# A change to a kernel

A Trainium2 kernel in raw Bass. Each change is traced through the code before it is run; then its result is given, and at the end why.

## The inputs

The reference program's inputs, by name, type and shape:

~~~text
x: float32 [6250, 64]
src: int32 [200000]
dst: int32 [200000]
edge_attr_32: float32 [200000, 32]
L0_gnn_W_int: float32 [160, 64]
L0_gnn_b_int: float32 [64]
L0_gnn_g_int: float32 [64]
L0_gnn_be_int: float32 [64]
L0_gnn_W_upd: float32 [160, 64]
L0_gnn_b_upd: float32 [64]
L0_gnn_g_upd: float32 [64]
L0_gnn_be_upd: float32 [64]
L0_gnn_g_bn: float32 [64]
L0_gnn_be_bn: float32 [64]
L1_gnn_w_l: float32 [64, 64]
L1_gnn_w_r: float32 [64, 64]
L1_gnn_b: float32 [64]
L2_gnn_nb_W: float32 [3, 64, 64]
L2_gnn_nb_b: float32 [3, 64]
L2_gnn_self_W: float32 [3, 64, 64]
L2_gnn_self_b: float32 [3, 64]
L2_gnn_att1_W: float32 [3, 128, 64]
L2_gnn_att1_b: float32 [3, 64]
L2_gnn_att2_W: float32 [3, 64, 1]
L2_gnn_att2_b: float32 [3, 1]
L3_gnn_W1: float32 [96, 64]
L3_gnn_b1: float32 [64]
L3_gnn_W2: float32 [64, 64]
L3_gnn_b2: float32 [64]
L3_gnn_gamma: float32 [64]
L3_gnn_beta: float32 [64]
~~~

## The kernel

This version passes the check below. Parts that the changes do not touch are left out, as marked.

~~~python
import concourse.bass as bass
from concourse import mybir
from contextlib import ExitStack
import numpy as np
fp32 = mybir.dt.float32
i32 = mybir.dt.int32
bf16 = mybir.dt.bfloat16
fp8 = mybir.dt.float8e4
ALU = mybir.AluOpType
ACT = mybir.ActivationFunctionType
AX = mybir.AxisListType
P = 128
N = 6250
F = 64
# ... lines 15 to 26 left out
C = 7
# ... lines 28 to 30 left out
IT = NBT
BATCH = C
KIT = IT // 4
KQ = IT // 12
QUADS = IT // 4
# ... lines 36 to 46 left out
    def __init__(self, eng, sem, per_step=0, k=None, before=0):
        self.eng, self.sem, self.n = eng, sem, before
        self.base = 0 if k is None else k * per_step
        self.last = before + per_step
# ... lines 51 to 56 left out
    def then(self, ins):
        self.mark(ins).wait()
# ... lines 59 to 62 left out
def b2(ap, n):
    return ap.unsqueeze(1).to_broadcast([ap.shape[0], n, ap.shape[1]])
# ... lines 65 to 69 left out
    def sem(self, name):
        self.sems.append(self.nc.alloc_semaphore(name=name))
        return self.sems[-1]
# ... lines 73 to 91 left out
        last = nc.tensor.matmul(flat[:, c:min(c + 512, flat.shape[1])], m.zeros_b[:, 0:P], m.zeros_b[:, 0:min(512, flat.shape[1] - c)],
                                start=first, stop=not first)
# ... lines 94 to 96 left out
class Staged:
    def __init__(self, nc, eng, table, parts, now, staged):
        self.nc, self.blocks, self.parts, self.now, self.staged = nc, Blocks(nc, eng, table), parts, now, staged
    def copy(self, it, i):
        blocks = self.blocks.of(it, i)
        self.nc.scalar.copy(self.now[:, i, :, :], self.parts[:, bass.ds(blocks[0], 1), :, :].rearrange("p a q f -> p (a q) f")).then_inc(self.staged, 1)
# ... lines 103 to 110 left out
def each4(eng, step, first=0, o=None, per=0):
    for it in range(first):
# ... lines 113 to 122 left out
    for it in range(first + rounds * 4, IT):
        step(it, it % 4, it // 4, it + 1 < IT, o)
def each12(eng, step, first=0, o=None, per=0):
    for it in range(first):
# ... lines 127 to 130 left out
        order = None if o is None else Order(eng, o.sem, per, k, start)
# ... lines 132 to 136 left out
    for it in range(first + rounds * 12, IT):
        step(it, it // 4 % 3, it % 4, it // 12, it + 1 < IT, o)
def look_ahead(it, n):
    return not isinstance(it, int) or it + n < IT
# ... lines 141 to 185 left out
def weight_loads(m, a):
    loads = []
    for i, n in enumerate(("int", "upd")):
        W, cols = a[f"W_{n}"], slice(i * F, (i + 1) * F)
# ... lines 190 to 199 left out
        for cols, n in ((slice(0, F), "nb"), (slice(F, 2 * F), "self")):
# ... lines 201 to 209 left out
def stage_count(nc, m, a):
    ROWS = 20
    STEPS = EC // HT
    with Stage(nc) as ctx:
        def sem(n):
            return ctx.sem(f"count_{n}")
        def sb(n, s, d=fp32):
            return ctx.enter_context(nc.sbuf_tensor(f"count_{n}", s, d))
        def ps(n):
            return ctx.enter_context(nc.psum_tensor(f"count_{n}", [P, 512], fp32))
        made, loaded, cleared, flat, zeroed = (sem(n) for n in ("made", "loaded", "cleared", "flat", "zeroed"))
        order, hot, counted, chunked, before_done, turned, turned_s, total, batched, tabled, gate = (sem(n) for n in (
            "order", "hot", "counted", "chunked", "before_done", "turned", "turned_s", "total", "batched", "tabled", "gate"))
# ... lines 223 to 345 left out
def stage_place(nc, m, a):
# ... lines 347 to 350 left out
    with ctx:
        def sem(n):
            return ctx.sem(f"place_{n}")
        def sb(n, s, d=fp32):
            return ctx.enter_context(nc.sbuf_tensor(f"place_{n}", s, d))
        rec = sb("rec", [P, 2, 16, RW])
        index = sb("index", [P, 2, 16], i32)
# ... lines 358 to 373 left out
        blanked, hot, counted, turned, ran, same_done, ranked, found, picked, placed, order, gate = (sem(n) for n in (
            "blanked", "hot", "counted", "turned", "ran", "same", "ranked", "found", "picked", "placed", "order", "gate"))
        features = a["e"].rearrange("(p c) f -> p c f", c=EC)
        with nc.Block() as block:
# ... lines 378 to 448 left out
            def _(dve):
# ... lines 450 to 484 left out
                with dve.Fori(0, PAIRS // 2) as k:
                    s = Order(dve, order, 2 * (2 * 3 + SMALL), k, o.n)
                    for j in range(2):
# ... lines 488 to 490 left out
                        at, part, batch, edge, chunk, there, t_part, t_batch = (x[:] for x in ints)
# ... lines 492 to 533 left out
    ctx, (order, var_sem, std_sem) = stage(nc, [f"{name}_{s}" for s in ("order", "var", "std")])
# ... lines 535 to 547 left out
def stage_turn(nc, m, name, x, turned, w=F):
# ... lines 549 to 603 left out
    ctx, (order,) = stage(nc, [f"{name}_order"])
# ... lines 605 to 609 left out
    ctx, (order, ready, whole, rest, mid, low) = stage(nc, [f"{name}_{n}" for n in ("order", "ready", "whole", "rest", "mid", "low")])
# ... lines 611 to 691 left out
def stage_attention(nc, m, l, turned, row_part3, col_part3):
# ... lines 693 to 696 left out
    with ctx:
        hidden_ps = [ctx.enter_context(nc.psum_tensor(f"att{l}_hid{j}", [P, 2, 512], fp32)) for j in range(2)]
        out_ps = [ctx.enter_context(nc.psum_tensor(f"att{l}_out{j}", [P, 8, 2 * F], fp32)) for j in range(2)]
        hidden = ctx.enter_context(nc.sbuf_tensor(f"att{l}_hidden", [P, 2, STEP * P], fp32))
        row_part = ctx.enter_context(nc.sbuf_tensor(f"att{l}_row", [P, 2, STEP, F], fp32))
        col_part = ctx.enter_context(nc.sbuf_tensor(f"att{l}_col", [P, 2, STEP, F], fp32))
        with nc.Block() as block:
            @block.tensor
            def _(pe):
                def first(k):
# ... lines 707 to 773 left out
    ctx, (order, summed, var_sem, std_sem) = stage(nc, ["gn_order", "gn_summed", "gn_var", "gn_std"])
# ... lines 775 to 804 left out
    ctx, (order, d_sem, mean_sem, var_sem, std_sem, neg_sem, log_sem, a_order) = stage(nc, ["co_" + s for s in (
        "order", "diff", "mean", "var", "std", "neg", "log", "act_order")])
# ... lines 807 to 851 left out
def stage_conv_spread(nc, m, src3):
    W = 2 * F
    ctx = Stage(nc)
    with ctx:
        def sem(n):
            return ctx.sem(f"cs_{n}")
        def sem4(n):
            return [sem(f"{n}{i}") for i in range(4)]
        def sb(n, s, d=fp32):
            return ctx.enter_context(nc.sbuf_tensor(f"cs_{n}", s, d))
# ... lines 862 to 864 left out
        turned = sb("turned", [P, 4, BATCH, P], fp8)
        now = sb("now", [P, 4, 3, W], bf16)
# ... lines 867 to 869 left out
        index = sb("index", [P, 4, 1], i32)
# ... lines 871 to 873 left out
        came, hot_stored, turned_stored, scattered = sem4("came"), sem4("hot_stored"), sem4("turned_stored"), sem4("scattered")
        hot, parted, copied, turn, turned_s, spread, taken_a, taken_v, order, gate = (sem(n) for n in (
# ... lines 876 to 882 left out
                def step(it, i, k, more, s):
                    sp.wait_ge(hot, it + 1)
                    sp.dma_start(m.hot_s[:, bass.ds(it, 1), :], as_words(onehot[:, i, :, :])).then_inc(hot_stored[i], 16)
                    sp.wait_ge(turned_s, it + 1)
                    sp.dma_start(m.turned_s[:, bass.ds(it, 1), :], as_words(turned[:, i, :, :])).then_inc(turned_stored[i], 16)
                    sp.dma_start(m.e_turned[:, bass.ds(it, 1), :], as_words(e_turned[:, i, :, :])).then_inc(turned_stored[i], 16)
                    if isinstance(it, int):
                        return
                    sp.wait_ge(taken_v, it + 3)
                    load(it + 4, i)
# ... lines 893 to 900 left out
                def step(it, i, k, more, s):
                    pool.wait_ge(taken_a, it + 3)
                    pool.wait_ge(taken_v, it + 3)
                    pool.sem_inc(gate, 1)
                    nc.gpsimd.indirect_dma_start(rows_d, bass.IndirectOffsetOnAxis(index[:, i, :], 0),
                                                 u[:, i, :], None).then_inc(scattered[i], 16)
# ... lines 907 to 960 left out
                def step(it, i, k, more, s):
                    if look_ahead(it, 2):
                        copy_e(it + 2, (i + 2) % 4, k + (i + 2) // 4)
                    if more:
                        turn_out(it + 1, (i + 1) % 4, k + (i + 1) // 4)
                    act.wait_ge(spread, it + 1)
                    if not isinstance(it, int) or it > 3:
                        act.wait_ge(scattered[i], k * 16)
                    act.sem_inc(gate, 1)
                    nc.scalar.copy(u[:, i, SPLIT * W:C * W].rearrange("p (t f) -> p t f", f=W), u_ps[i % 2][:, SPLIT:C, :]).then_inc(taken_a, 1)
                    if look_ahead(it, 4):
                        table.copy(it + 4, i)
# ... lines 973 to 1010 left out
def stage_conv_stats(nc, m, dst3, sum_acc, square_acc):
    W = 2 * F
    ctx = Stage(nc)
    with ctx:
        def sem(n):
            return ctx.sem(f"ct_{n}")
        def sem4(n):
            return [sem(f"{n}{i}") for i in range(4)]
        def sb(n, s, d=fp32):
            return ctx.enter_context(nc.sbuf_tensor(f"ct_{n}", s, d))
# ... lines 1021 to 1024 left out
        turned = sb("turned", [P, 4, BATCH, P], fp8)
        now = sb("now", [P, 4, 3, W], bf16)
# ... lines 1027 to 1029 left out
        came, hot_stored, turned_stored = sem4("came"), sem4("hot_stored"), sem4("turned_stored")
        hot, turn, turned_s, spread, valued, squared, added, summed, gate = (sem(n) for n in (
            "hot", "turn", "turned_s", "spread", "valued", "squared", "added", "summed", "gate"))
        with nc.Block() as block:
# ... lines 1034 to 1037 left out
                def step(it, i, k, more, s):
                    sp.wait_ge(hot, it + 1)
                    sp.dma_start(m.hot_d[:, bass.ds(it, 1), :], as_words(onehot[:, i, :, :])).then_inc(hot_stored[i], 16)
                    sp.wait_ge(turned_s, it + 1)
                    sp.dma_start(m.turned_d[:, bass.ds(it, 1), :], as_words(turned[:, i, :, :])).then_inc(turned_stored[i], 16)
                    if isinstance(it, int):
                        return
                    sp.wait_ge(squared, it + 3)
                    load(it + 4, i)
# ... lines 1047 to 1053 left out
            def _(dve):
# ... lines 1055 to 1071 left out
                def step(it, i, k, more, s):
# ... lines 1073 to 1083 left out
                    nc.vector.tensor_tensor(sum_acc[:], sum_acc[:], v[:, i % 2, :, :], ALU.add).then_inc(summed, 1)
# ... lines 1085 to 1089 left out
            def _(act):
# ... lines 1091 to 1094 left out
                def turn_out(it, i, k):
# ... lines 1096 to 1098 left out
                    nc.scalar.copy(turned[:, i, :, :], turn_ps[:], saturate=False).then_inc(turned_s, 1)
                def step(it, i, k, more, s):
                    if more:
                        turn_out(it + 1, (i + 1) % 4, k + (i + 1) // 4)
                    act.wait_ge(valued, it + 3)
                    act.wait_ge(added, it + 2)
                    act.sem_inc(gate, 1)
                    nc.scalar.copy(m.map_d[:, bass.ds(it, 1)], u[:, i, C * W + C:UW])
                    nc.scalar.square(square[:, i % 2, :, :], v[:, i % 2, :, :]).then_inc(squared, 1)
                    if look_ahead(it, 4):
                        table.copy(it + 4, i)
# ... lines 1110 to 1123 left out
                def step(it, i, k, more, s):
                    if more:
                        turn_in(it + 1, (i + 1) % 4)
                    pe.wait_ge(turned_s, it + 1)
                    pe.wait_ge(valued, it + 1)
                    pe.wait_ge(staged, it + 1)
                    pe.sem_inc(gate, 1)
                    for t in range(BATCH):
                        for n in range(3):
                            last = nc.tensor.matmul(v_ps[i % 2][:, t, :], turned[:, i, t, :], now[:, i, n, :],
                                                    start=n == 0, stop=n == 2)
                    last.then_inc(spread, 1)
                turn_in(0, 0)
                each4(pe, step)
def stage_conv_messages(nc, m, dst3, scale, acc):
    W = 2 * F
    ctx = Stage(nc)
    with ctx:
        def sem(n):
            return ctx.sem(f"cm_{n}")
        def sb(n, s, d=fp32):
            return ctx.enter_context(nc.sbuf_tensor(f"cm_{n}", s, d))
# ... lines 1146 to 1149 left out
        turned = sb("turned", [P, 4, BATCH, P], fp8)
        now = sb("now", [P, 4, 3, W], bf16)
# ... lines 1152 to 1156 left out
        scaled, spread, valued, gated, near, damped, softened, opened, weighed, summed, added, order, gate = (sem(n) for n in (
            "scaled", "spread", "valued", "gated", "near", "damped", "softened", "opened", "weighed", "summed", "added", "order", "gate"))
        hot_d = m.hot_d.bitcast(bf16)
        with nc.Block() as block:
# ... lines 1161 to 1168 left out
                def step(it, s, i, k, more, _):
                    if look_ahead(it, 12):
                        sp.wait_ge(spread, it + 9)
                        load_turned(it + 12, i)
                    if look_ahead(it, 12):
                        sp.wait_ge(weighed, it + 3)
                        load(it + 12, s * 4 + i)
# ... lines 1176 to 1185 left out
            def _(pool):
# ... lines 1187 to 1189 left out
                def step(it, i, k, more, s):
                    if look_ahead(it, 4):
                        pool.wait_ge(summed, it + 3)
                        load_hot(it + 4, i)
# ... lines 1194 to 1197 left out
            def _(pe):
# ... lines 1199 to 1208 left out
                def step(it, s, i, k, more, _):
                    if look_ahead(it, 9):
                        spread_in(it + 9, (i + 1) % 4, k * 3 + s + 2 + (i + 1) // 4)
                    pe.wait_ge(hot_came[i], (k * 3 + s) * 16 + 16)
                    pe.wait_ge(weighed, it + 3)
                    pe.wait_ge(added, it + 1)
                    pe.sem_inc(gate, 1)
                    for t in range(BATCH):
                        last = nc.tensor.matmul(sums[i % 2][:, 0, :], onehot[:, i, t, :], message[:, i % 2, t, :],
                                                start=t % C == 0, stop=t % C == C - 1)
                    last.then_inc(summed, 1)
# ... lines 1220 to 1223 left out
            def _(act):
                stager = Staged(nc, act, m.table_d, dst3, now, staged)
# ... lines 1226 to 1246 left out
                def step(it, s, i, k, more, _):
                    group = k * 3 + s + 1
                    if look_ahead(it, 12):
                        stage_blocks(it + 12, i)
                    if i == 0 and look_ahead(it, 4):
                        fold(it + 4, (s + 1) % 3)
                    if i == 1 and look_ahead(it, 3):
                        damp(group, (s + 1) % 3)
                    if i == 2 and look_ahead(it, 2):
                        soften(group, (s + 1) % 3)
                    if i == 3 and look_ahead(it, 5):
                        close(it + 5, (s + 2) % 3)
# ... lines 1259 to 1271 left out
            def _(dve):
# ... lines 1273 to 1276 left out
                dve.sem_inc(summed, 2)
                o.mark(nc.vector.memset(acc, 0.0))
                dve.sem_inc(added, 2)
                def rescale(it, n, round):
                    dve.wait_ge(u_came[n], round * 16 + 16)
                    dve.sem_inc(gate, 1)
                    nc.vector.tensor_tensor(v[:, n, :, :], v[:, n, :, :], b2(scale[:], BATCH), ALU.mult).then_inc(scaled, 1)
# ... lines 1284 to 1288 left out
                def open_up(it, s, i, k):
# ... lines 1290 to 1292 left out
                    nc.vector.scalar_tensor_tensor(out=v[:, n, :, F:W], in0=v[:, n, :, F:W], scalar=0.0,
                                                   in1=log[:, s, i, :, :], op0=ALU.max, op1=ALU.add).then_inc(opened, 1)
                def weigh(it, s, i, k):
                    dve.wait_ge(opened, it + 1)
                    dve.wait_ge(gated, k * 3 + s + 1)
                    dve.wait_ge(summed, it + 1)
                    dve.sem_inc(gate, 1)
                    n = s * 4 + i
                    nc.vector.tensor_tensor(message[:, i % 2, :, :], v[:, n, :, 0:F], v[:, n, :, F:W], ALU.mult).then_inc(weighed, 1)
                def collect(it, i, s):
                    blocks = table.of(it, i)
                    dve.wait_ge(summed, it + 3)
                    dve.wait_ge(added, it + 2)
# ... lines 1306 to 1308 left out
                    nc.vector.tensor_tensor(to, to, sums[i % 2][:, 0, :], ALU.add).then_inc(added, 1)
# ... lines 1310 to 1328 left out
def stage_spread(nc, m, name, turned_dram, table, parts, out):
    ctx = Stage(nc)
    with ctx:
        def sem(n):
            return ctx.sem(f"{name}_{n}")
        def sb(n, s, d=fp32):
            return ctx.enter_context(nc.sbuf_tensor(f"{name}_{n}", s, d))
        turned = sb("turned", [P, 3, 4, BATCH, P], fp8)
        rows = sb("rows", [P, 3, 4, BATCH, F])
        now = sb("now", [P, 4, 3, F], bf16)
        staged = sem("staged")
        rows_ps = [ctx.enter_context(nc.psum_tensor(f"{name}_rows_ps{i}", [P, 8, F], fp32))[:, 0:BATCH, :] for i in range(4)]
        came, written = [sem(f"came{s}") for s in range(3)], [sem(f"written{s}") for s in range(3)]
        spread, taken, gate = (sem(n) for n in ("spread", "taken", "gate"))
        with nc.Block() as block:
            @block.sync
            def _(sp):
                def load(quad, s):
                    sp.dma_start(turned[:, s, :, :, :].rearrange("p i t n -> p (i t n)").bitcast(fp32).rearrange("p (b w) -> p b w", b=4),
                                 turned_dram[:, bass.ds(quad * 4, 4), :]).then_inc(came[s], 16)
                def step(it, s, i, k, more, _):
                    if i == 3:
                        sp.wait_ge(taken, it + 5)
                        sp.dma_start(out[:, bass.ds((k * 3 + s) * 4, 4), :],
                                     rows[:, s, :, :, :].rearrange("p i (b c) f -> p (i b) (c f)", c=C)).then_inc(written[s], 16)
                    if i == 3 and look_ahead(it, 12):
                        sp.wait_ge(spread, it + 1)
                        load(k * 3 + s + 3, s)
                for s in range(3):
                    load(s, s)
                each12(sp, step)
# ... lines 1360 to 1362 left out
            def _(pe):
                def step(it, s, i, k, more, _):
                    if i == 0:
                        pe.wait_ge(came[s], k * 16 + 16)
                    pe.wait_ge(taken, it + 1)
                    pe.wait_ge(staged, it + 1)
                    pe.sem_inc(gate, 1)
                    for t in range(BATCH):
                        for n in range(3):
                            last = nc.tensor.matmul(rows_ps[i][:, t, :], turned[:, s, i, t, :], now[:, i, n, :],
                                                    start=n == 0, stop=n == 2)
                    last.then_inc(spread, 1)
                each12(pe, step)
            @block.scalar
            def _(act):
                act.sem_inc(taken, 4)
                stager = Staged(nc, act, table, parts, now, staged)
                for i in range(4):
                    stager.copy(i, i)
                def step(it, s, i, k, more, _):
                    act.wait_ge(spread, it + 1)
                    if i == 0 and (not isinstance(it, int) or it > 11):
                        act.wait_ge(written[s], k * 16)
                    act.sem_inc(gate, 1)
                    nc.scalar.copy(rows[:, s, i, :, :], rows_ps[i][:]).then_inc(taken, 1)
                    if look_ahead(it, 4):
                        stager.copy(it + 4, i)
                each12(act, step, first=12)
def stage_mlp_spread(nc, m, parts):
    ctx = Stage(nc)
    with ctx:
        def sem(n):
            return ctx.sem(f"ms_{n}")
        def sb(n, s, d=fp32):
            return ctx.enter_context(nc.sbuf_tensor(f"ms_{n}", s, d))
        turned = sb("turned", [P, 3, 4, BATCH, P], fp8)
        e_turned = sb("e_turned", [P, 3, 4, BATCH, P], bf16)
        rows = sb("rows", [P, 3, 4, BATCH, F])
        now = sb("now", [P, 4, 3, F], bf16)
        staged = sem("staged")
        rows_ps = [ctx.enter_context(nc.psum_tensor(f"ms_rows_ps{i}", [P, 8, F], fp32))[:, 0:BATCH, :] for i in range(4)]
        came, e_came, written = [sem(f"came{s}") for s in range(3)], [sem(f"e_came{s}") for s in range(3)], [sem(f"written{s}") for s in range(3)]
        spread, taken, gate = (sem(n) for n in ("spread", "taken", "gate"))
        with nc.Block() as block:
            @block.sync
            def _(sp):
                def load(quad, s):
                    sp.dma_start(turned[:, s, :, :, :].rearrange("p i t n -> p (i t n)").bitcast(fp32).rearrange("p (b w) -> p b w", b=4),
                                 m.turned_s[:, bass.ds(quad * 4, 4), :]).then_inc(came[s], 16)
                    sp.dma_start(quad_words(e_turned[:, s, :, :, :]), m.e_turned[:, bass.ds(quad * 4, 4), :]).then_inc(e_came[s], 16)
                def step(it, s, i, k, more, _):
                    if i == 3:
                        sp.wait_ge(taken, it + 5)
                        sp.dma_start(m.cols_all[:, bass.ds((k * 3 + s) * 4, 4), :],
                                     rows[:, s, :, :, :].rearrange("p i (b c) f -> p (i b) (c f)", c=C)).then_inc(written[s], 16)
                        if look_ahead(it, 12):
                            sp.wait_ge(spread, it + 1)
                            load(k * 3 + s + 3, s)
                for s in range(3):
                    load(s, s)
                each12(sp, step)
# ... lines 1424 to 1426 left out
            def _(pe):
                def step(it, s, i, k, more, _):
                    if i == 0:
                        pe.wait_ge(came[s], k * 16 + 16)
# ... lines 1431 to 1435 left out
                    for t in range(BATCH):
# ... lines 1437 to 1439 left out
                        for n in range(3):
                            last = nc.tensor.matmul(at, turned[:, s, i, t, :], now[:, i, n, :],
                                                    start=False, stop=n == 2)
                    last.then_inc(spread, 1)
                each12(pe, step)
            @block.scalar
            def _(act):
                act.sem_inc(taken, 4)
                stager = Staged(nc, act, m.table_s, parts, now, staged)
                for i in range(4):
                    stager.copy(i, i)
                def step(it, s, i, k, more, _):
                    act.wait_ge(spread, it + 1)
                    if i == 0 and (not isinstance(it, int) or it > 11):
                        act.wait_ge(written[s], k * 16)
                    act.sem_inc(gate, 1)
                    nc.scalar.activation(rows[:, s, i, :, :], rows_ps[i][:], ACT.Relu).then_inc(taken, 1)
                    if look_ahead(it, 4):
                        stager.copy(it + 4, i)
                each12(act, step, first=12)
def stage_sum(nc, m, name, acc, degree):
    ctx = Stage(nc)
    with ctx:
        def sem(n):
            return ctx.sem(f"{name}_{n}")
        def sb(n, s, d=fp32):
            return ctx.enter_context(nc.sbuf_tensor(f"{name}_{n}", s, d))
# ... lines 1467 to 1469 left out
        index = sb("index", [P, 12, 1], i32)
        sums = ctx.enter_context(nc.psum_tensor(f"{name}_sums_ps", [P, 56, F], fp32))
        degrees = ctx.enter_context(nc.psum_tensor(f"{name}_degrees_ps", [P, 512], fp32))[:, 0:NB].unsqueeze(2)
        came, rows_came = [sem(f"came{s}") for s in range(3)], [sem(f"rows_came{n}") for n in range(12)]
        indexed, halved, parted, summed, added, order, gate = (sem(n) for n in ("indexed", "halved", "parted", "summed", "added", "order", "gate"))
        table_rows = m.cols_all.rearrange("p n w -> (p n) w")
        with nc.Block() as block:
            @block.sync
            def _(sp):
                def load(quad, s):
                    sp.dma_start(onehot[:, s, :, :, :].rearrange("p i t n -> p (i t n)").bitcast(fp32).rearrange("p (b w) -> p b w", b=4),
                                 m.hot_d[:, bass.ds(quad * 4, 4), :]).then_inc(came[s], 16)
                def step(it, s, i, k, more, _):
                    if i == 3 and look_ahead(it, 12):
                        sp.wait_ge(summed, it + 5)
                        load(k * 3 + s + 3, s)
                for s in range(3):
                    load(s, s)
                each12(sp, step)
            @block.scalar
            def _(act):
                def next_index(it, n):
                    nc.scalar.copy(index[:, n, :], m.map_d[:, bass.ds(it, 1)]).then_inc(indexed, 1)
                def step(it, s, i, k, more, _):
                    if look_ahead(it, 8):
                        act.wait_ge(summed, it + 1)
                        act.sem_inc(gate, 1)
                        next_index(it + 8, (s * 4 + i + 8) % 12)
                for n in range(8):
                    next_index(n, n)
                each12(act, step)
            @block.gpsimd
            def _(pool):
                def step(it, s, i, k, more, _):
                    pool.wait_ge(indexed, it + 1)
                    pool.sem_inc(gate, 1)
                    nc.gpsimd.indirect_dma_start(rows[:, s * 4 + i, :], None, table_rows,
                                                 bass.IndirectOffsetOnAxis(index[:, s * 4 + i, :], 0)).then_inc(rows_came[s * 4 + i], 16)
                each12(pool, step)
            @block.vector
            def _(dve):
                o = Order(dve, order)
                def halve(it, s, i, k):
                    dve.wait_ge(rows_came[s * 4 + i], k * 16 + 16)
                    dve.wait_ge(summed, it + 1)
# ... lines 1515 to 1519 left out
                def step(it, s, i, k, more, order):
                    halve(it, s, i, k)
                dve.sem_inc(summed, 4)
                each12(dve, step)
                dve.wait_ge(summed, IT + 5)
                nc.vector.tensor_copy(acc[:, :, 0:F], sums[:, 0:NB, :])
                if degree:
                    nc.vector.tensor_copy(acc[:, :, F:F + 1], degrees)
            @block.tensor
            def _(pe):
                table = Blocks(nc, pe, m.table_d)
                add_zeros(nc, m, sums[:], True)
                if degree:
                    add_zeros(nc, m, degrees, True)
                def step(it, s, i, k, more, _):
                    if i == 0:
                        pe.wait_ge(came[s], k * 16 + 16)
                    pe.wait_ge(parted, it + 1)
                    blocks = table.of(it, i)
                    pe.sem_inc(gate, 1)
                    for t in range(BATCH):
                        at = slice(t * F, (t + 1) * F)
                        for part in (rows[:, s * 4 + i, at], low[:, i, 0, at], low[:, i, 1, at]):
                            last = nc.tensor.matmul(block_of(sums, blocks[0]), onehot[:, s, i, t, :],
                                                    upper(part), start=False, stop=False)
                        if degree:
                            last = nc.tensor.matmul(block_of(degrees, blocks[0]), onehot[:, s, i, t, :], m.ones_b[:],
                                                    start=False, stop=False)
                    last.then_inc(summed, 1)
                each12(pe, step)
                if degree:
                    add_zeros(nc, m, degrees, False)
                add_zeros(nc, m, sums[:], False).then_inc(summed, 1)
def stage_masks(nc, m, l, row_part3, mask, rowsum):
    name = f"mask{l}"
    ctx = Stage(nc)
    with ctx:
        def sem(n):
            return ctx.sem(f"{name}_{n}")
        def sb(n, s, d=fp32):
            return ctx.enter_context(nc.sbuf_tensor(f"{name}_{n}", s, d))
        turned = sb("turned", [P, 3, 4, BATCH, P], fp8)
        onehot = sb("onehot", [P, 3, 4, BATCH, P], bf16)
        cols = sb("cols", [P, 12, C * F])
        index = sb("index", [P, 12, 1], i32)
        hidden = sb("hidden", [P, 2, BATCH, F])
        logit = sb("logit", [P, 3, 4 * BATCH])
        mask_now = sb("mask_now", [P, 4 * BATCH])
        now = sb("now", [P, 4, 3, F], bf16)
        staged = sem("staged")
        mask3 = sb("mask3", [P, 3, 4 * BATCH, 3], bf16)
        first = sb("first", [P, 1])
        part_ps = [ctx.enter_context(nc.psum_tensor(f"{name}_part_ps{j}", [P, 8, F], fp32))[:, 0:BATCH, :] for j in range(4)]
# ... lines 1573 to 1580 stand in the diff
            def _(sp):
                def load(quad, s):
                    sp.dma_start(turned[:, s, :, :, :].rearrange("p i t n -> p (i t n)").bitcast(fp32).rearrange("p (b w) -> p b w", b=4),
                                 m.turned_s[:, bass.ds(quad * 4, 4), :]).then_inc(came[s], 16)
                def load_hot(quad, s):
                    sp.dma_start(onehot[:, s, :, :, :].rearrange("p i t n -> p (i t n)").bitcast(fp32).rearrange("p (b w) -> p b w", b=4),
                                 m.hot_s[:, bass.ds(quad * 4, 4), :]).then_inc(hot_came[s], 16)
                def step(it, s, i, k, more, _):
                    if i == 3 and look_ahead(it, 12):
                        sp.wait_ge(part, it + 1)
                        load(k * 3 + s + 3, s)
                        sp.wait_ge(summed, k * 3 + s + 1)
                        load_hot(k * 3 + s + 3, s)
                for s in range(3):
                    load(s, s)
                    load_hot(s, s)
                each12(sp, step)
# ... lines 1598 to 1631 stand in the diff
                quads = Blocks(nc, pe, m.table_s)
                add_zeros(nc, m, sums, True)
                def collect(quad, s, k):
                    pe.wait_ge(hot_came[s], k * 16 + 16)
                    pe.wait_ge(masked, quad + 1)
                    pe.sem_inc(gate, 1)
                    for h in range(4):
                        blocks = quads.of(quad * 4 + h, h)
                        for t in range(BATCH):
# ... lines 1641 to 1665 stand in the diff
                    dve.wait_ge(opened, quad + 1)
                    dve.sem_inc(gate, 1)
                    order.then(nc.vector.tensor_scalar(mask_now[:], logit[:, s, :], ZETA - GAMMA, GAMMA, ALU.mult, ALU.add))
                    order.then(nc.vector.tensor_scalar(mask_now[:], mask_now[:], 0.0, 1.0, ALU.max, ALU.min))
# ... lines 1670 to 1689 stand in the diff
def stage_hop(nc, m, name, mask, acc):
    ctx = Stage(nc)
    with ctx:
        def sem(n):
            return ctx.sem(f"{name}_{n}")
        def sb(n, s, d=fp32):
            return ctx.enter_context(nc.sbuf_tensor(f"{name}_{n}", s, d))
        onehot = sb("onehot", [P, 3, 4, BATCH, P], bf16)
        x = sb("x", [P, 12, BATCH, F])
        index = sb("index", [P, 12, 1], i32)
        parts = sb("parts", [P, 4, 3, BATCH * F])
        sums = ctx.enter_context(nc.psum_tensor(f"{name}_sums_ps", [P, 56, F], fp32))
        came, arrived = [sem(f"came{s}") for s in range(3)], [sem(f"arrived{n}") for n in range(12)]
        indexed, weighted, halved, parted, summed, added, order, gate = (sem(n) for n in (
            "indexed", "weighted", "halved", "parted", "summed", "added", "order", "gate"))
        table = m.cols_all.rearrange("p n w -> (p n) w")
        with nc.Block() as block:
            @block.sync
            def _(sp):
                def load(quad, s):
                    sp.dma_start(onehot[:, s, :, :, :].rearrange("p i t n -> p (i t n)").bitcast(fp32).rearrange("p (b w) -> p b w", b=4),
                                 m.hot_s[:, bass.ds(quad * 4, 4), :]).then_inc(came[s], 16)
                def step(it, s, i, k, more, _):
                    if i == 3 and look_ahead(it, 12):
                        sp.wait_ge(summed, it + 5)
                        load(k * 3 + s + 3, s)
                for s in range(3):
                    load(s, s)
                each12(sp, step)
            @block.gpsimd
            def _(pool):
                def step(it, s, i, k, more, _):
                    pool.wait_ge(indexed, it + 1)
                    pool.sem_inc(gate, 1)
                    nc.gpsimd.indirect_dma_start(x[:, s * 4 + i, :, :].rearrange("p c f -> p (c f)"), None, table,
                                                 bass.IndirectOffsetOnAxis(index[:, s * 4 + i, :], 0)).then_inc(arrived[s * 4 + i], 16)
                each12(pool, step)
            @block.scalar
            def _(act):
                def next_index(it, n):
                    nc.scalar.copy(index[:, n, :], m.map[:, bass.ds(it, 1)]).then_inc(indexed, 1)
                def step(it, s, i, k, more, _):
                    act.wait_ge(arrived[s * 4 + i], k * 16 + 16)
                    act.wait_ge(summed, it + 1)
                    act.sem_inc(gate, 1)
                    if look_ahead(it, 8):
                        next_index(it + 8, (s * 4 + i + 8) % 12)
                    for t in range(BATCH):
                        last = nc.scalar.activation(parts[:, i, 0, t * F:(t + 1) * F], x[:, s * 4 + i, t, :], ACT.Copy,
                                                    scale=mask[:, bass.ds(it * BATCH + t, 1)])
                    last.then_inc(weighted, 1)
                act.sem_inc(summed, 4)
                for n in range(8):
                    next_index(n, n)
                each12(act, step)
            @block.vector
            def _(dve):
# ... lines 1747 to 1755 left out
                def step(it, s, i, k, more, order):
                    split(it, i)
                each12(dve, step)
                dve.wait_ge(summed, IT + 5)
                nc.vector.tensor_copy(acc, sums[:, 0:NB, :])
            @block.tensor
            def _(pe):
                blocks_s = Blocks(nc, pe, m.table_s)
                add_zeros(nc, m, sums[:], True)
                def step(it, s, i, k, more, _):
                    if i == 0:
                        pe.wait_ge(came[s], k * 16 + 16)
                    pe.wait_ge(parted, it + 1)
                    blocks = blocks_s.of(it, i)
                    pe.sem_inc(gate, 1)
                    for t in range(BATCH):
                        for q in range(3):
                            last = nc.tensor.matmul(block_of(sums, blocks[0]), onehot[:, s, i, t, :],
                                                    upper(parts[:, i, q, t * F:(t + 1) * F]), start=False, stop=False)
                    last.then_inc(summed, 1)
                each12(pe, step)
                add_zeros(nc, m, sums[:], False).then_inc(summed, 1)
def build(nc, a, out):
    m = Net()
    top = ExitStack()
    with top:
        def sb(n, s, d=fp32, ctx=top):
            return ctx.enter_context(nc.sbuf_tensor(n, s, d))
# ... lines 1784 to 1795 left out
        m.att2, m.att2_b = sb("att2", [P, LAYERS, F]), sb("att2_b", [P, LAYERS])
        m.gain, m.shift = sb("gain", [P, 2 * F]), sb("shift", [P, 2 * F])
        m.g_bn, m.be_bn, m.gamma3, m.beta3 = (sb(n, [P, F]) for n in ("g_bn", "be_bn", "gamma3", "beta3"))
        m.map, m.map_d = sb("map", [P, NBT], i32), sb("map_d", [P, NBT], i32)
# ... lines 1800 to 1808 left out
            m.before, m.after = sb("before", [P, P], ctx=sort), sb("after", [P, P], ctx=sort)
# ... lines 1810 to 1820 left out
        with ExitStack() as conv:
            scale, shift = sb("bn_scale", [P, 2 * F], ctx=conv), sb("bn_shift", [P, 2 * F], ctx=conv)
            node3 = sb("node3", [P, NB, 3, 2 * F], bf16, conv)
            with ExitStack() as kept:
# ... lines 1825 to 1837 left out
                def normed(o):
                    o.then(nc.vector.tensor_tensor(part_dst[:], part_dst[:], b2(scale[:], NB), ALU.mult))
                    o.then(nc.vector.tensor_tensor(part_dst[:], part_dst[:], b2(shift[:], NB), ALU.add))
# ... lines 1841 to 1851 left out
        def mean(o):
            o.then(nc.vector.tensor_scalar(inverse[:], m.acc[:, :, F], 1.0, None, ALU.max))
            o.then(nc.vector.reciprocal(inverse[:], inverse[:]))
            o.then(nc.vector.tensor_tensor(m.out[:], m.acc[:, :, 0:F], b3(inverse[:], F), ALU.mult))
# ... lines 1856 to 1862 left out
        with ExitStack() as hops:
# ... lines 1864 to 1869 left out
            for l in range(LAYERS):
# ... lines 1871 to 1879 left out
                def after(o):
                    o.then(nc.vector.tensor_tensor(m.H[:], m.H[:], b3(inv_root[:], F), ALU.mult))
# ... lines 1882 to 1900 left out
def stage_degree(nc, m, l, rowsum, inv_root, x, scaled3):
    ctx, (order, rooted, ready, made, whole, rest, mid) = stage(nc, [f"deg{l}_{s}" for s in (
        "order", "rooted", "ready", "made", "whole", "rest", "mid")])
    with ctx:
        scaled = ctx.enter_context(nc.sbuf_tensor(f"deg{l}_scaled", [P, NB, F], fp32))
        with nc.Block() as block:
            @block.vector
            def _(dve):
# ... lines 1909 to 1914 left out
                for k in range(NB // STEP):
                    at = slice(k * STEP, (k + 1) * STEP)
                    nc.vector.tensor_tensor(scaled[:, at, :], x[:, at, :], b3(inv_root[:, at], F), ALU.mult).then_inc(made, 1)
# ... lines 1918 to 1929 left out
            def _(act):
                act.wait_ge(ready, 1)
                nc.scalar.activation(inv_root[:], inv_root[:], ACT.Sqrt).then_inc(rooted, 1)
                def middle(k):
                    at = slice(k * STEP, (k + 1) * STEP)
                    act.wait_ge(rest, k + 1)
                    nc.scalar.copy(scaled3[:, at, 1, :], scaled[:, at, :]).then_inc(mid, 1)
                for k in range(NB // STEP):
                    at = slice(k * STEP, (k + 1) * STEP)
                    act.wait_ge(made, k + 1)
                    nc.scalar.copy(scaled3[:, at, 0, :], scaled[:, at, :]).then_inc(whole, 1)
# ... lines 1941 to 1944 left out
    ctx, (order, var_sem, std_sem, ready, stored) = stage(nc, ["ln_" + s for s in ("order", "var", "std", "ready", "stored")])
# ... lines 1946 to 1989 left out
~~~

## The check

Each version is built for the chip and then run in the instruction-level simulator with its race detector on. The run must end, and the outputs must be finite and agree with the reference within bounds. A version can fail by a data race, a semaphore race, a deadlock, NaN or inf, wrong values, a read of memory that it has not written, or a refusal by the build. The simulator fills memory that was never written with NaN and refuses most reads of bytes that still belong to an earlier tile.

## Change 1, to the kernel above

~~~diff
--- before.py
+++ after.py
@@ -1573,8 +1573,8 @@
         sums = ctx.enter_context(nc.psum_tensor(f"{name}_sums_ps", [P, 512], fp32))[:, 0:3 * NB].rearrange("p (b c) -> p b c", c=3)
         came, hot_came = [sem(f"came{s}") for s in range(3)], [sem(f"hot_came{s}") for s in range(3)]
         arrived = [sem(f"arrived{n}") for n in range(12)]
-        indexed, part, hid, logits, opened, masked, summed, added, order, gate = (sem(n) for n in (
-            "indexed", "part", "hid", "logits", "opened", "masked", "summed", "added", "order", "gate"))
+        indexed, part, copied, hid, logits, opened, masked, summed, added, order, gate = (sem(n) for n in (
+            "indexed", "part", "copied", "hid", "logits", "opened", "masked", "summed", "added", "order", "gate"))
         table = m.cols_all.rearrange("p n w -> (p n) w")
         with nc.Block() as block:
             @block.sync
@@ -1598,34 +1598,37 @@
             @block.gpsimd
             def _(pool):
                 def step(it, s, i, k, more, _):
-                    pool.wait_ge(indexed, it + 1)
+                    pool.wait_ge(copied, it + 5)
                     pool.sem_inc(gate, 1)
                     nc.gpsimd.indirect_dma_start(cols[:, s * 4 + i, :], None, table,
-                                                 bass.IndirectOffsetOnAxis(index[:, s * 4 + i, :], 0)).then_inc(arrived[s * 4 + i], 16)
+                                                 bass.IndirectOffsetOnAxis(index[:, s * 4 + i, :], 0),
+                                                 compute_op=ALU.add).then_inc(arrived[s * 4 + i], 16)
                 each12(pool, step)
             @block.scalar
             def _(act):
-                def next_index(it, n):
-                    nc.scalar.copy(index[:, n, :], m.map[:, bass.ds(it, 1)]).then_inc(indexed, 1)
+                def lay(it, n):
+                    act.wait_ge(part, it + 1)
+                    act.sem_inc(gate, 1)
+                    nc.scalar.copy(index[:, n, :], m.map[:, bass.ds(it, 1)])
+                    nc.scalar.copy(cols[:, n, :].rearrange("p (c f) -> p c f", f=F), part_ps[n % 4][:]).then_inc(copied, 1)
                 def step(it, s, i, k, more, _):
                     if look_ahead(it, 8):
                         act.wait_ge(hid, it + 1)
                         act.sem_inc(gate, 1)
-                        next_index(it + 8, (s * 4 + i + 8) % 12)
-                    if look_ahead(it, 4):
-                        act.wait_ge(part, it + 1)
-                        act.sem_inc(gate, 1)
-                        stager.copy(it + 4, i)
+                        lay(it + 8, (s * 4 + i + 8) % 12)
+                    if look_ahead(it, 12):
+                        stager.copy(it + 12, i)
                     if i == 3:
                         act.wait_ge(logits, it + 3)
                         act.sem_inc(gate, 1)
                         nc.scalar.activation(logit[:, s, :], logit[:, s, :], ACT.Sigmoid, bias=m.att2_b[:, l:l + 1]).then_inc(opened, 1)
                 nc.scalar.activation(first[:], m.att2_b[:, l:l + 1], ACT.Sigmoid)
                 stager = Staged(nc, act, m.table_s, row_part3, now, staged)
-                for n in range(8):
-                    next_index(n, n)
                 for i in range(4):
                     stager.copy(i, i)
+                for n in range(8):
+                    lay(n, n)
+                    stager.copy(n + 4, n % 4)
                 each12(act, step)
             @block.tensor
             def _(pe):
@@ -1641,25 +1644,32 @@
                             last = nc.tensor.matmul(block_of(sums, blocks[0]), onehot[:, s, h, t, :], mask3[:, s, h * BATCH + t, :],
                                                     start=False, stop=False)
                     last.then_inc(summed, 1)
-                def step(it, s, i, k, more, _):
+                def look_up(it, n, k):
+                    if n % 4 == 0:
+                        pe.wait_ge(came[n // 4], k * 16 + 16)
                     pe.wait_ge(staged, it + 1)
-                    if i == 0:
-                        pe.wait_ge(came[s], k * 16 + 16)
-                    pe.wait_ge(hid, it + 1)
+                    pe.wait_ge(copied, it + 1)
                     pe.sem_inc(gate, 1)
                     for t in range(BATCH):
-                        for n in range(3):
-                            last = nc.tensor.matmul(part_ps[i][:, t, :], turned[:, s, i, t, :], now[:, i, n, :],
-                                                    start=n == 0, stop=n == 2)
+                        for q in range(3):
+                            last = nc.tensor.matmul(part_ps[n % 4][:, t, :], turned[:, n // 4, n % 4, t, :], now[:, n % 4, q, :],
+                                                    start=q == 0, stop=q == 2)
                     last.then_inc(part, 1)
+                def step(it, s, i, k, more, _):
+                    n = s * 4 + i + 8
+                    if look_ahead(it, 8):
+                        look_up(it + 8, n % 12, k + n // 12)
                     if i == 3 and (not isinstance(it, int) or it > 3):
                         collect(k * 3 + s - 1, (s - 1) % 3, k + (s - 1) // 3)
+                for n in range(8):
+                    look_up(n, n, 0)
                 each12(pe, step, first=4)
                 collect(QUADS - 1, 2, KQ - 1)
                 add_zeros(nc, m, sums, False).then_inc(summed, 1)
             @block.vector
             def _(dve):
                 o = Order(dve, order)
+                dve.sem_inc(copied, 4)
                 dve.sem_inc(hid, 4)
                 dve.sem_inc(logits, 2)
                 def weigh(quad, s, k, order):
@@ -1670,20 +1680,19 @@
                     nc.vector.tensor_copy(mask[:, bass.ds(quad * 4 * BATCH, 4 * BATCH)], mask_now[:])
                     split3(nc, order, mask_now[:], [mask3[:, s, :, n] for n in range(3)]).then_inc(masked, 1)
                 def step(it, s, i, k, more, order):
-                    dve.wait_ge(part, it + 1)
-                    dve.wait_ge(arrived[s * 4 + i], k * 16 + 16)
+                    n = s * 4 + i
+                    dve.wait_ge(arrived[n], k * 16 + 16)
                     dve.wait_ge(logits, it + 1)
                     dve.sem_inc(gate, 1)
                     j = i % 2
-                    nc.vector.tensor_tensor(hidden[:, j, :, :], part_ps[i][:], cols[:, s * 4 + i, :].rearrange("p (c f) -> p c f", f=F),
-                                            ALU.add).then_inc(hid, 1)
+                    nc.vector.scalar_tensor_tensor(out=hidden[:, j, :, :], in0=cols[:, n, :].rearrange("p (c f) -> p c f", f=F), scalar=0.0,
+                                                   in1=b2(m.att2[:, l, :], BATCH), op0=ALU.max, op1=ALU.mult).then_inc(hid, 1)
                     dve.wait_ge(hid, it + 5)
-                    order.then(nc.vector.scalar_tensor_tensor(out=hidden[:, j, :, :], in0=hidden[:, j, :, :], scalar=0.0,
-                                                              in1=b2(m.att2[:, l, :], BATCH), op0=ALU.max, op1=ALU.mult))
+                    dve.sem_inc(gate, 1)
                     nc.vector.tensor_reduce(logit[:, s, i * BATCH:(i + 1) * BATCH], hidden[:, j, :, :], AX.X, ALU.add).then_inc(logits, 1)
                     if i == 1 and (not isinstance(it, int) or it > 3):
                         weigh(k * 3 + s - 1, (s - 1) % 3, k, order)
-                each12(dve, step, first=4, o=o, per=12 + 3 * 5)
+                each12(dve, step, first=4, o=o, per=3 * 5)
                 weigh(QUADS - 1, 2, KQ - 1, o)
                 dve.wait_ge(summed, QUADS + 1)
                 nc.vector.tensor_copy(rowsum, sums)
~~~

### Trace

1. Hunks in order.
 - Hunk 1 adds semaphore `copied`. `indexed` stays allocated, but nothing uses it.
 - Pool: waits `copied >= it + 5`, and the gather into `cols[:, n, :]` gains `compute_op=ALU.add`.
 - ACT: `next_index` becomes `lay`, which writes `index[n]` and copies `part_ps[n % 4]` to `cols[n]`. The stager now runs 12 ahead, and the prologue lays 0..7.
 - PE: `look_up` runs 8 ahead into `part_ps[n % 4]`, with the `hid` wait replaced by `copied`. `collect` stays in the step, after `look_up`.
 - DVE: `copied` is seeded with 4, the wait on `part` goes, the add goes, and one `scalar_tensor_tensor` reads `cols` directly. `per` drops to `3 * 5`.

2. `copied` counts. The seed is 4 and `lay(it)` brings it to it+5. Pool at it=0 waits 5, so `lay(0)` is done; at it=20 it waits 25. The index copy has no increment of its own, but the following cols copy on the same engine has one, and the Trainium skill (PSUM page) calls the ScalarE queue strict FIFO. Could ACT's increments stand in for the seed? `lay(0)` needs `part >= 1`, which needs `look_up(0)`, which needs `copied >= 1`, and only the seed can give that.

3. PSUM reuse. `look_up(it)` waits `copied >= it + 1`, that is `lay(it-4)`, the last reader of bank it%4. `look_up(4)` waits 5. In the step, `(s*4+i+8) % 12` modulo 4 equals i, so both engines name the same bank. DVE no longer touches `part_ps`. The banks are ordered.

4. `now` reuse. In step it, `copy(it+12, i)` replaces the data of it+8. `lay(it+8)` just before it waits `part >= it + 9`, so that reader is done. In the prologue, `copy(n+4)` follows `lay(n)`. `staged` reaches 12 after the prologue and it+13 after step it; `look_up(it+8)` wants it+9. This closes.

5. `cols` and `index` reuse. `lay(it+8)` overwrites the slot of it-4 and waits `hid >= it + 1`, which is 4+(it-4)+1, the read of it-4. That read followed `arrived`, so the old gather is also done. For it=4, slot 0 waits `hid >= 5`. Each accumulate starts after the ACT write and no other access overlaps it. The Trainium skill (DMA page) puts accumulate on SWDGE, which is GpSimd, and asks for unique destination elements; a gather into 128 partitions names each once.

6. Values and DVE ordering. `cols` now holds part plus gathered row, then max 0, then times att2, as before. The reduce waits `hid >= it + 5`, its own input. `hidden[j]` is protected by `logits >= it + 1`, the reduce of it-2. The twelve removed `order.then` calls match `per` falling from 27 to 15.

7. Deadlock question. PE step 7 runs `look_up(15)`, needing turned quad 3, which SP loads at step 3 before its `summed >= 1` wait. Then `collect(0)` needs `masked >= 1`: DVE step 5, then ACT step 3, then `look_up(11)` in PE step 3. PE step 8 needs quad 4, which SP loads after `summed >= 1`, already given in PE step 7. Middle quads shift this by 4. No cycle appears.

8. The removed DVE wait `part >= it + 1` has another duty. `mask3` has three slots: `weigh(q)` writes slot q%3 and `collect(q-3)` on PE reads it. `weigh` waits on `opened` and on DVE's own `order`, with no wait on `summed`. Is `collect(q-3)` still finished before `weigh(q)`? Before the change, DVE step it waited for PE's look-up of it in PE step it, well after that collect. Now the look-up sits 8 steps earlier.

9. Middle trip. `weigh(q)` runs in DVE step 4q+5. Its `arrived` chain goes through `lay(4q+5)` to `look_up(4q+5)` in PE step 4q-3. `collect(q-3)` is in PE step 4(q-2)+3 = 4q-5, earlier on PE, whose matmuls complete in program order per the Trainium skill (TensorE page). This is ordered. For q = QUADS-2 the steps are IT-11 and IT-13, ordered too.

10. Last trip. `weigh(QUADS - 1, 2, KQ - 1, o)` follows DVE step IT-1 at once. Its chain is `arrived` of IT-1, `lay(IT-1)`, `part >= IT`, `look_up(IT-1)`, which PE runs in step IT-9. In that step i=3, and its quad is QUADS-3, so after the look-up the same step runs `collect(QUADS-4)`, with s=0 and slot (0-1)%3 = 2. The final `weigh` writes slot 2. `part` is incremented by the look-up, before this collect.

11. Another path from `collect(QUADS-4)` to DVE? Its increment is `summed`, reaching QUADS-3. SP waits for it only before the last `load_hot`, which feeds `hot_came`, waited on by PE. The turned load for quad QUADS-1 comes before that `summed` wait. ACT steps IT-8..IT-1 do no `lay`, so they wait on nothing from PE; the `opened` increment follows `logits`, from DVE itself. Pool waits only on `copied`. No later `part` increment exists. DVE's `wait_ge(summed, QUADS + 1)` stands after the final `weigh`. `gate` is only incremented in the printed lines.

12. So the three `split3` writes of `mask3[:, 2]` by DVE and the matmul reads of `mask3[:, 2, ...]` in `collect(QUADS-4)` have no ordering between them. `collect(QUADS-4)` waits `masked >= QUADS-3`, which orders it after an older write only. In time PE is probably far ahead, but nothing enforces it.

13. Weighing. Banks, `cols`, `now`, counts and values close. The open place is the tail of the loop, where the dropped `part` wait had carried the `mask3` reuse. A detector that follows ordering should report an SBUF data race on `mask3` slot 2. A lesser uncertainty is whether the builder accepts `compute_op` on the indirect DMA. The forecast is a data race.

Verdict before the run: it fails with a data race (chance of passing: 13 in 100).

### Result

The version failed with a data race.

~~~text
RaceCondition: Single-core race (core 0)
WRITE(mask0_mask3) without proper synchronization with prior op READ(mask0_mask3) which is PE instruction #72314, but this WRITE is only synchronized with PE instructions through #72313.
Prior Instruction I-13510 :  PE Matmult out=[dt.float32@mask0_sums_ps_set:R[PE_tmp_13508][[512, 128], [1, 3]]] in=[dt.bfloat16@mask0_mask3_set+168:[[252, 128], [1, 3]], dt.bfloat16@mask0_onehot_set+7168:[[10752, 128], [1, 128]]] start_tensor_calc=False stop_tensor_calc=False tile_size=(128, 128) tile_position=(0, 0) 
Current Instruction I-14118 : DVE TensorCopy out=[dt.bfloat16@mask0_mask3_set+168:[[252, 128], [3, 28]]] in=[dt.float32@mask0_mask_now_set:[[28, 128], [1, 28]]]  update:S[mask0_order]++1
~~~

## Trying a fix

Steps 10 to 12 found it: offset +168 is `mask3` slot 2, PE #72314 reads it in `collect(QUADS - 4)`, and DVE I-14118 overwrites it in the final `weigh`. That call needs `summed >= QUADS - 3`; step 9 shows the looped calls already ordered.

~~~diff
--- before.py
+++ after.py
@@ -1694,4 +1694,5 @@
                         weigh(k * 3 + s - 1, (s - 1) % 3, k, order)
                 each12(dve, step, first=4, o=o, per=3 * 5)
+                dve.wait_ge(summed, QUADS - 3)
                 weigh(QUADS - 1, 2, KQ - 1, o)
                 dve.wait_ge(summed, QUADS + 1)
~~~

Each `collect` adds one to `summed`, so `QUADS - 3` counts `collect(0)` through `collect(QUADS - 4)`. The last of these needs only the older `weigh(QUADS - 4)`, so no cycle forms. Later increments follow on PE after the counted ones, which rules out a semaphore race. The remaining risk is a later fault in the accumulate gather or in values, hidden so far; the printed counts speak against one. Chance of passing: 88 in 100.

The patched version passed the check.

The run confirms that ordering the final `weigh` removes the reported race, with `compute_op` and the 8-step look-ahead kept; the patched version was not run on a chip. The wait cures the fault and gives up only the overlap of the final `weigh` with `collect(QUADS - 4)`. Putting `collect` before `look_up` in the PE step is another place, untried. "needs only the older `weigh(QUADS - 4)`" is false: `collect` also waits on `hot_came[s]` and follows the earlier work on PE. None of that needs the final `weigh`, so no cycle forms.

## Why change 1 failed

The deciding rule is this: a slot that another engine reads may be rewritten only after a semaphore, or a chain of them, has carried its last reader's completion to the writer. Before the change, `part >= it + 1` at `it = IT-1` reached the look-up in PE step IT-1, well past that collect. The Trainium skill's architecture page calls unsynchronised access by independent engines a real hazard, so a chip could feed PE the mask of quad QUADS-1 for quad QUADS-4 if PE ran late.

The trace in hindsight. The forecast was right, and steps 10 to 12 decided it. Step 13 speaks of "the dropped `part` wait"; that wait did order the old kernel, but the eight-step look-ahead is what empties it, since `part >= IT` would still be met before this collect. Step 12's "three `split3` writes" rests on a left-out body; the message confirms one as a TensorCopy. Its "PE is probably far ahead" is a guess. The doubt in step 13 about `compute_op` is settled for the build and the simulator: the patched version keeps it and passed.

To carry over. When a producer is moved several steps ahead of other work on its engine, list every buffer whose reuse relied on its semaphore, and check the call after the loop, where no later look-ahead supplies the order.
